# A change to a kernel

A Trainium2 kernel in raw Bass for eight cores. Each change is traced through the code before it is run; then its result is given, and at the end why.

## The inputs

From the reference program:

~~~python
kernel_name = 'mk_sandwich_d1_jaxref_1024_f8de48'
def setup_inputs(seed: int = 0):
    np.random.seed(seed)
    _w = jnp.asarray
    def _L0_attn_setup():
        import math
        import jax, jax.numpy as jnp
        import numpy as np
        NUM_HEAD = 16
        BLOCK_SIZE = 2048
        def get_slopes(n):
            def pow2(n):
                start = 2 ** (-2 ** (-(math.log2(n) - 3)))
                return [start * start ** i for i in range(n)]
            if math.log2(n).is_integer():
                return pow2(n)
            c = 2 ** math.floor(math.log2(n))
            return pow2(c) + get_slopes(2 * c)[0::2][:n - c]
        key = jax.random.key(seed)
        ks = jax.random.split(key, 5)
        B, T, C = (4, 2048, 1024)
        x = jax.random.normal(ks[0], (B, T, C), dtype=jnp.float32)
        Wq = 0.02 * jax.random.normal(ks[1], (C, C), dtype=jnp.float32)
        Wk = 0.02 * jax.random.normal(ks[2], (C, C), dtype=jnp.float32)
        Wv = 0.02 * jax.random.normal(ks[3], (C, C), dtype=jnp.float32)
        Wo = 0.02 * jax.random.normal(ks[4], (C, C), dtype=jnp.float32)
        return {'x': x, 'Wq': Wq, 'Wk': Wk, 'Wv': Wv, 'Wo': Wo}
    _L0_attn_in = _L0_attn_setup()
    def _L0_ffn_setup():
        import jax, jax.numpy as jnp
        import numpy as np
        E = 8
        TOP_K = 2
        LN_EPS = 1e-05
        def _layernorm(x, g, b):
            mu = jnp.mean(x, axis=-1, keepdims=True)
            var = jnp.var(x, axis=-1, keepdims=True)
            return (x - mu) * jax.lax.rsqrt(var + LN_EPS) * g + b
        key = jax.random.key(seed)
        ks = jax.random.split(key, 4)
        B, T, H, HF = (4, 2048, 1024, 2048)
        s_in = 1.0 / np.sqrt(H)
        s_hid = 1.0 / np.sqrt(HF)
        return {'x': jax.random.normal(ks[0], (B, T, H), dtype=jnp.float32), 'ln_g': jnp.ones((H,), dtype=jnp.float32), 'ln_b': jnp.zeros((H,), dtype=jnp.float32), 'rW': jax.random.normal(ks[1], (H, E), dtype=jnp.float32) * s_in, 'rb': jnp.zeros((E,), dtype=jnp.float32), 'W1': jax.random.normal(ks[2], (E, H, HF), dtype=jnp.float32) * s_in, 'b1': jnp.zeros((E, HF), dtype=jnp.float32), 'W2': jax.random.normal(ks[3], (E, HF, H), dtype=jnp.float32) * s_hid, 'b2': jnp.zeros((E, H), dtype=jnp.float32)}
    _L0_ffn_in = _L0_ffn_setup()
    _d = {
        "L0_attn_x": _L0_attn_in["x"],
        "L0_attn_Wq": _L0_attn_in["Wq"],
        "L0_attn_Wk": _L0_attn_in["Wk"],
        "L0_attn_Wv": _L0_attn_in["Wv"],
        "L0_attn_Wo": _L0_attn_in["Wo"],
        "L0_ffn_ln_g": _L0_ffn_in["ln_g"],
        "L0_ffn_ln_b": _L0_ffn_in["ln_b"],
        "L0_ffn_rW": _L0_ffn_in["rW"],
        "L0_ffn_rb": _L0_ffn_in["rb"],
        "L0_ffn_W1": _L0_ffn_in["W1"],
        "L0_ffn_b1": _L0_ffn_in["b1"],
        "L0_ffn_W2": _L0_ffn_in["W2"],
        "L0_ffn_b2": _L0_ffn_in["b2"],
    }
    _x0 = _d["L0_attn_x"]
    _d["L0_attn_x"] = jax.random.normal(jax.random.fold_in(jax.random.key(seed), 1), (8, 2048, 1024), dtype=_x0.dtype)
    del _x0
    return _d
~~~

## The kernel

This version passes the check below. Parts that the changes do not touch are left out, as marked.

~~~python
import math
import contextlib
import numpy as np
import concourse.bass as bass
import concourse.mybir as mybir
from concourse.bass_utils import run_bass_kernel_spmd
F32 = mybir.dt.float32
BF16 = mybir.dt.bfloat16
U8 = mybir.dt.uint8
I32 = mybir.dt.int32
U32 = mybir.dt.uint32
AF = mybir.ActivationFunctionType
ALU = mybir.AluOpType
AX = mybir.AxisListType.X
C = 1024
NH = 16
HD = 64
E = 8
HF = 2048
EPS = 1e-5
BLK = 2048
CCH = C // 128
FCH = HF // 128
RW = 160
RT_COLS = 120
QW = [128, 128, 256, 256] + [512] * 12
def _acol_map(T):
    m = {}
    col = 0
    for h in range(NH):
        qw = QW[h]
        for qb in range(T // qw):
            qe = qb * qw + qw - 1
            for kb in range(qe // 128 + 1):
                m[(h, qb, kb)] = col
                col += 1
    return m, col
AR_A = 0
AR_B = 32768
AR_C = 65536
AR_D = 98304
AR_E = 131072
AR_F = 147456
AR_TOTAL = 163840
def _slopes(n):
    def pow2(m):
        start = 2 ** (-(2 ** (-(math.log2(m) - 3))))
        return [start * start ** i for i in range(m)]
    if math.log2(n).is_integer():
        return pow2(n)
    c = 2 ** math.floor(math.log2(n))
    return pow2(c) + _slopes(2 * c)[0::2][:n - c]
def build_core_program(T=2048):
    assert T == BLK
    TC = T // 128
    QC = T // 512
    THC = TC // 2
    HL = T // 2
    NPAIR_D = 102
    NB = 23
    NCH = 4
    NTAB = E * NCH * 128
    ZROW = 520
    SLOTS = E * BLK
    nc = bass.Bass("TRN2", target_bir_lowering=False)
    x_in = nc.dram_tensor("x", [T, C], F32, kind="ExternalInput").ap()
    Wq = nc.dram_tensor("Wq", [C, C], F32, kind="ExternalInput").ap()
    Wk = nc.dram_tensor("Wk", [C, C], F32, kind="ExternalInput").ap()
    Wv = nc.dram_tensor("Wv", [C, C], F32, kind="ExternalInput").ap()
    Wo = nc.dram_tensor("Wo", [C, C], F32, kind="ExternalInput").ap()
    W1 = nc.dram_tensor("W1", [E, C, HF], F32, kind="ExternalInput").ap()
    W2 = nc.dram_tensor("W2", [E, HF, C], F32, kind="ExternalInput").ap()
    b2v = nc.dram_tensor("b2", [E, C], F32, kind="ExternalInput").ap()
    rWv = nc.dram_tensor("rW", [C, E], F32, kind="ExternalInput").ap()
    lgb = nc.dram_tensor("lgb", [128, 2 * CCH], F32, kind="ExternalInput").ap()
    b1r = nc.dram_tensor("b1r", [E * 128, FCH], F32, kind="ExternalInput").ap()
    rbc = nc.dram_tensor("rbc", [128, E], F32, kind="ExternalInput").ap()
    amap, acols = _acol_map(T)
    alibi_in = nc.dram_tensor("alibi", [128, acols], F32, kind="ExternalInput").ap()
    masks_in = nc.dram_tensor("masks", [128, 4 * 512], BF16, kind="ExternalInput").ap()
    ident_in = nc.dram_tensor("ident", [128, 128], BF16, kind="ExternalInput").ap()
    bcon_in = nc.dram_tensor("bcon", [128, 128], BF16, kind="ExternalInput").ap()
    tri_in = nc.dram_tensor("tri", [128, 256], BF16, kind="ExternalInput").ap()
    rtab_in = nc.dram_tensor("rtab", [128, RT_COLS], F32, kind="ExternalInput").ap()
    idtab_in = nc.dram_tensor("idtab", [128, 17], I32, kind="ExternalInput").ap()
    y_out = nc.dram_tensor("y", [T, C], F32, kind="ExternalOutput").ap()
    x1d = nc.dram_tensor("x1d", [T, C], F32, kind="Internal").ap()
    accd = nc.dram_tensor("accd", [T + 128, C], F32, kind="Internal").ap()
    zsd = nc.dram_tensor("zsd", [SLOTS + 128, ZROW], I32, kind="Internal").ap()
    w1d = nc.dram_tensor("w1d", [NTAB, 4096], BF16, kind="Internal").ap()
    w2d = nc.dram_tensor("w2d", [NTAB, 4096], BF16, kind="Internal").ap()
    groups = []
    n_sc = n_pv = n_mk = 0
    slab_pv = [0, 0, 0, 0]
    for pi in range(NH // 2):
        qw = QW[2 * pi]
        for qb in range(T // qw):
            K = (qb * qw + qw - 1) // 128 + 1
            g = {"pi": pi, "qb": qb, "qw": qw, "qs": qb * qw, "K": K,
                 "score": {}, "slab": {}, "mask": {}, "pv": {}}
            for kb in range(K + 1):
                if kb < K:
                    for hp in range(2):
                        g["slab"][(kb, hp)] = slab_pv[(kb % 2) * 2 + hp]
                        g["score"][(kb, hp)] = n_sc
# ... lines 106 to 115 left out
    G = len(groups)
    es = contextlib.ExitStack()
    with es:
        arena = es.enter_context(nc.sbuf_tensor("arena", [128, AR_TOTAL], U8))
        ar_base = nc.lookup_mloc(arena).addr
        def vt(name, shape, dtype, byte_off):
            return nc.alloc_sbuf_tensor_at(name, shape, dtype, offset=ar_base + byte_off)
# ... lines 123 to 132 left out
        ring = [vt("ring%d" % i, [128, 4096], BF16, AR_B + i * 8192) for i in range(16)]
# ... lines 134 to 145 left out
        lgb_s = es.enter_context(nc.sbuf_tensor("lgb_s", [128, 2 * CCH], F32))
        rbc_s = es.enter_context(nc.sbuf_tensor("rbc_s", [128, E], F32))
        ident_s = es.enter_context(nc.sbuf_tensor("ident_s", [128, 128], BF16))
        bcon_s = es.enter_context(nc.sbuf_tensor("bcon_s", [128, 128], BF16))
        tri_s = es.enter_context(nc.sbuf_tensor("tri_s", [128, 256], BF16))
        rtab_s = es.enter_context(nc.sbuf_tensor("rtab_s", [128, RT_COLS], F32))
        idtab_s = es.enter_context(nc.sbuf_tensor("idtab_s", [128, 17], I32))
        rW_s = es.enter_context(nc.sbuf_tensor("rW_s", [128, CCH * E], F32))
        rWg_s = es.enter_context(nc.sbuf_tensor("rWg_s", [128, CCH * E], BF16))
        b2_s = es.enter_context(nc.sbuf_tensor("b2_s", [8, C], BF16))
        wT_s = es.enter_context(nc.sbuf_tensor("wT_s", [8, 256], BF16))
        zrow = es.enter_context(nc.sbuf_tensor("zrow", [128, 6 * ZROW], I32))
        att = es.enter_context(nc.sbuf_tensor("att", [128, 18048], U8))
# ... lines 159 to 164 left out
        accst = nc.alloc_sbuf_tensor_at("accst", [128, 2 * C], F32, offset=at_base)
        tb = nc.alloc_sbuf_tensor_at("tb", [128, 1024], F32, offset=at_base + 8192)
        lbr_s = nc.alloc_sbuf_tensor_at("lbr_s", [128, CCH * 128], F32, offset=at_base + 11904)
        stF = nc.alloc_sbuf_tensor_at("stF", [128, TC * 24], F32, offset=at_base + 8192)
# ... lines 169 to 171 left out
        b1g = [es.enter_context(nc.sbuf_tensor("b1g%d" % i, [128, FCH], F32)) for i in range(2)]
        stP = es.enter_context(nc.sbuf_tensor("stP", [128, 128], F32))
        st3 = es.enter_context(nc.sbuf_tensor("st3", [128, TC * 40], F32))
        lgS = es.enter_context(nc.sbuf_tensor("lgS", [128, 4 * 64], F32))
        mskS = es.enter_context(nc.sbuf_tensor("mskS", [128, TC * 16], BF16))
        macS = es.enter_context(nc.sbuf_tensor("macS", [128, (TC + 1) * 8], BF16))
        slotF = es.enter_context(nc.sbuf_tensor("slotF", [128, TC * 2], F32))
        slotI = es.enter_context(nc.sbuf_tensor("slotI", [128, TC * 2], I32))
        ebS = es.enter_context(nc.sbuf_tensor("ebS", [128, NB], F32))
        zidx = es.enter_context(nc.sbuf_tensor("zidx", [128, 2 * NB], I32))
        widx = es.enter_context(nc.sbuf_tensor("widx", [128, NCH * NB], I32))
        bidx = es.enter_context(nc.sbuf_tensor("bidx", [128, NB], I32))
        tokI = es.enter_context(nc.sbuf_tensor("tokI", [128, 2 * NB], I32))
        wv = es.enter_context(nc.sbuf_tensor("wv", [128, 4 * NB], F32))
        wsum = es.enter_context(nc.sbuf_tensor("wsum", [128, 2 * NB], F32))
        epsv = es.enter_context(nc.sbuf_tensor("epsv", [128, 1], F32))
        ps = es.enter_context(nc.psum_tensor("ps", [128, 8 * 512], F32))
        PB = [ps[:, i * 512:(i + 1) * 512] for i in range(6)]
        PT = [ps[:, (6 + i) * 512:(7 + i) * 512].bitcast(BF16) for i in range(2)]
        def sem(name):
            return es.enter_context(nc.semaphore(name))
# ... lines 193 to 202 left out
        s_first = [sem("s_first%d" % i) for i in range(8)]
        s_ring = [sem("s_ring%d" % i) for i in range(16)]
        s_sca = [sem("s_scatter0"), sem("s_scatter1")]
        s_accl = [sem("s_acc_load%d" % i) for i in range(8)]
        s_x1l = [sem("s_x1_load%d" % i) for i in range(4)]
# ... lines 208 to 224 left out
        def vgp(pair):
            if pair < NPAIR_D:
                return vgD[:, pair * RW:(pair + 1) * RW]
            p = pair - NPAIR_D
            return vgF[:, p * RW:(p + 1) * RW]
        def pair_rows(dram, tc, lo, hi):
            return dram[tc * 128:(tc + 2) * 128, lo:hi].rearrange("(two p) c -> p two c", p=128)
        def two(tile, lo):
            return tile[:, lo:lo + 2048].rearrange("p (two q) -> p two q", two=2)
        def x1_slot(t):
            return x1_t[:, (t % 8) * C:(t % 8) * C + C]
        def x0_slot(t):
            return x0_t[:, (t % 3) * C:(t % 3) * C + C]
        def st(t, lo, hi):
            return st3[:, t * 40 + lo:t * 40 + hi]
        def zrow_slot(t):
            return zrow[:, (t % 6) * ZROW:(t % 6) * ZROW + ZROW]
        def chunk_view(dram, n):
            return dram[n * 128:(n + 1) * 128, :]
        def ring_of(b, i):
            return (b * 8 + i) % 16
        def sp_program(e):
# ... lines 247 to 282 left out
                                in_=accst[:, (t % 2) * C:(t % 2) * C + C]).then_inc(s_accst[t % 2], 16)
            e.wait_ge(s_o, 2 * (NB - 1))
            for i in range(4):
                e.dma_start(out=x1T[i][:, :].rearrange("p (f q) -> p f q", f=4),
                            in_=x1d[i * 512:(i + 1) * 512, :].rearrange(
                                "(f p) c -> p f c", p=128)).then_inc(s_x1l[i], 16)
            e.wait_ge(s_o, 2 * NB)
            e.wait_ge(s_sca[0], 16 * NB)
            e.wait_ge(s_sca[1], 16 * NB)
            for i in range(8):
                e.dma_start(out=two(accT[i // 2], (i % 2) * 2048),
                            in_=pair_rows(accd, 2 * i, 0, C)).then_inc(s_accl[i], 16)
            for i in range(8):
                e.wait_ge(s_fout, 2 * i + 2)
                e.dma_start(out=pair_rows(y_out, 2 * i, 0, C),
                            in_=two(accT[i // 2], (i % 2) * 2048)).then_inc(s_y, 16)
            e.wait_ge(s_y, 16 * 8)
        def precast(e, n):
            e_, j = n // 8, n % 8
            if n >= 4:
                e.wait_ge(s_pc[n % 4], 16 * (n // 4))
            if j < 4:
                dst = chunk_view(w1d, e_ * NCH + j).rearrange("p (cc f) -> p cc f", cc=CCH)
                src = W1[e_, :, j * 512:(j + 1) * 512].rearrange("(cc p) f -> p cc f", p=128)
            else:
                dst = chunk_view(w2d, e_ * NCH + j - 4).rearrange("p (fc h) -> p fc h", fc=4)
                src = W2[e_, (j - 4) * 512:(j - 3) * 512, :].rearrange("(fc p) h -> p fc h", p=128)
            e.dma_start(out=dst, in_=src).then_inc(s_pc[n % 4], 16)
        def gather_z(e, b):
            if b >= 2:
                e.wait_ge(s_tz, b - 1)
                e.wait_ge(s_meta, b - 1)
            for h in range(2):
                e.indirect_dma_start(
                    out=zg[b % 2][:, h * ZROW:(h + 1) * ZROW], out_offset=None, in_=zsd[:, :],
                    in_offset=bass.IndirectOffsetOnAxis(ap=zidx[:, 2 * b + h:2 * b + h + 1],
                                                        axis=0)).then_inc(s_zg[b % 2], 16)
            if b >= 2:
                e.wait_ge(s_gelu, 16 * (b - 1))
            e.indirect_dma_start(
                out=b1g[b % 2][:, :], out_offset=None, in_=b1r[:, :],
                in_offset=bass.IndirectOffsetOnAxis(ap=bidx[:, b:b + 1], axis=0)).then_inc(s_b1[b % 2], 16)
        def gather_w(e, b, i):
            slot = ring_of(b, i)
            j = i % NCH
            src = w1d if i < NCH else w2d
            e.indirect_dma_start(
                out=ring[slot][:, :], out_offset=None, in_=src[:, :],
                in_offset=bass.IndirectOffsetOnAxis(ap=widx[:, b * NCH + j:b * NCH + j + 1],
                                                    axis=0)).then_inc(s_ring[slot], 16)
        def scatter_o(e, b, h):
            e.wait_ge(s_ev, 2 * b + h + 1)
            if h == 1 or b > 0:
                e.wait_ge(s_sca[1 - h], 16 * (b + h))
            e.indirect_dma_start(
                out=accd[:, :],
                out_offset=bass.IndirectOffsetOnAxis(ap=tokI[:, 2 * b + h:2 * b + h + 1], axis=0),
                in_=ob[h][:, :], in_offset=None, compute_op=ALU.add).then_inc(s_sca[h], 16)
        def pool_program(e):
            e.dma_start(out=rW_s[:, :].rearrange("p (cc e) -> p cc e", cc=CCH),
                        in_=rWv.rearrange("(cc p) e -> p cc e", p=128)).then_inc(s_small, 16)
            e.dma_start(out=b2_s[:, :], in_=b2v[:, :]).then_inc(s_small, 16)
            n = 0
            for wi, Wm in enumerate((Wq, Wk, Wv, Wo)):
                for hf in range(2):
                    if wi == 1 or wi == 2:
                        e.wait_ge(s_qkmm, 32 * (wi - 1) + 16 * (hf + 1))
                    if wi == 3:
                        e.wait_ge(s_vmm, 2 * TC)
                    e.dma_start(out=wsl[hf][:, :].rearrange("p (cc d) -> p cc d", cc=CCH),
                                in_=Wm[:, hf * 512:(hf + 1) * 512].rearrange(
                                    "(cc p) d -> p cc d", p=128)).then_inc(s_w[hf], 16)
                if wi < 3:
                    for k in range(4):
                        precast(e, n)
                        n += 1
            while n < E * 8:
                precast(e, n)
                n += 1
            for t in range(TC):
                e.wait_ge(s_slot, t + 1)
                e.wait_ge(s_zp, t + 1)
                for k in range(2):
                    e.indirect_dma_start(
                        out=zsd[:, :],
                        out_offset=bass.IndirectOffsetOnAxis(ap=slotI[:, 2 * t + k:2 * t + k + 1], axis=0),
                        in_=zrow_slot(t), in_offset=None).then_inc(s_zs[t % 6], 16)
            e.wait_ge(s_zi, 32)
            for i in range(6):
                e.wait_ge(s_zs[i], 32 * ((TC - 1 - i) // 6 + 1))
            for i in range(4):
                e.wait_ge(s_pc[i], 16 * (E * 2))
            e.wait_ge(s_tab, 1)
            gather_z(e, 0)
            e.wait_ge(s_d8, TC)
            e.wait_ge(s_x1st[0], 16 * (TC // 2))
            e.wait_ge(s_x1st[1], 16 * (TC // 2))
            for i in range(4):
                gather_w(e, 1, i)
            gather_z(e, 1)
            for i in range(4, 8):
                gather_w(e, 1, i)
            e.wait_ge(s_accst[0], 16 * (TC // 2))
            e.wait_ge(s_accst[1], 16 * (TC // 2))
            for b in range(NB):
                if b >= 1:
                    scatter_o(e, b - 1, 1)
                if b + 2 < NB:
                    gather_z(e, b + 2)
                    for i in range(4):
                        e.wait_ge(s_h, FCH * b + 4 * i + 4)
                        gather_w(e, b + 2, i)
                scatter_o(e, b, 0)
                if b + 2 < NB:
                    for i in range(4, 8):
                        if i < 7:
                            e.wait_ge(s_w2r, 3 * b + i - 3)
                        else:
                            e.wait_ge(s_o, 2 * b + 2)
                        gather_w(e, b + 2, i)
            scatter_o(e, NB - 1, 1)
        def pe_program(e):
            e.wait_ge(s_const, 16 * 9)
            for tc in range(TC):
                z1 = z1pp[:, (tc % 3) * 1024:(tc % 3) * 1024 + 1024]
                e.wait_ge(s_z0, tc + 1)
                if tc >= 2:
                    e.wait_ge(s_ev0, tc - 1)
                for cc in range(CCH):
                    ins = e.transpose(PT[tc % 2][:, cc * 128:(cc + 1) * 128],
                                      z1[:, cc * 128:(cc + 1) * 128], ident_s[:, :])
                ins.then_inc(s_tr0, 1)
            e.wait_ge(s_small, 32)
            e.wait_ge(s_rwg, 1)
            for cc in range(CCH):
                ins = e.matmul(PB[4][:, 0:E], lbr_s[:, cc * 128:(cc + 1) * 128],
                               rW_s[:, cc * E:(cc + 1) * E], start=(cc == 0), stop=(cc == CCH - 1))
            ins.then_inc(s_rb, 1)
            e.wait_ge(s_ev0, TC)
            for wi in range(2):
                for hf in range(2):
                    e.wait_ge(s_w[hf], 16 * (wi + 1))
                    for dc in range(4):
                        for tp in range(2):
                            n = wi * 16 + hf * 8 + dc * 2 + tp
                            if n >= 2:
                                e.wait_ge(s_qkev, 2 * (n - 1))
                            for cc in range(CCH):
                                lw = wsl[hf][:, cc * 512 + dc * 128:cc * 512 + dc * 128 + 128]
                                for half in range(2):
                                    ts4 = tp * 2 + half
                                    ins = e.matmul(PB[2 * tp + half][:, 0:512], lw,
                                                   Trz1[:, cc * T + ts4 * 512:cc * T + ts4 * 512 + 512],
                                                   start=(cc == 0), stop=(cc == CCH - 1))
                                    if cc == CCH - 1:
                                        ins.then_inc(s_qkmm, 1)
            e.wait_ge(s_ones, 1)
            e.wait_ge(s_rbr, 1)
            for tc in range(TC):
                for ds in range(2):
                    n = 2 * tc + ds
                    if n < 2:
# ... lines 445 to 454 left out
            def bcast(gi):
                g = groups[gi]
                gpar = gi % 2
                for hp in range(2):
                    drow = 64 if hp == 0 else 32
                    rslot = gpar * 2 + hp
                    e.wait_ge(s_rc, 2 * gi + hp + 1)
                    e.wait_ge(s_stg, 2 * gi + hp + 1)
                    lw = bcon_s[drow:drow + 32, :]
                    e.matmul(PB[2 + 2 * gpar + hp][:, 0:g["qw"]], lw,
                             recb_s[drow:drow + 32, rslot * 512:rslot * 512 + g["qw"]],
                             start=True, stop=True, tile_position=(drow, 0)).then_inc(s_bc, 1)
            for gi, g in enumerate(groups):
# ... lines 468 to 471 left out
                for kb in range(K + 1):
                    if kb < K:
                        for hp in range(2):
# ... lines 475 to 477 left out
                            r0 = hp * 64
                            tile = None if hp == 0 else (64, 0)
                            lw = kT[r0:r0 + 64, pi * T + kb * 128:pi * T + kb * 128 + 128]
                            e.matmul(PB[hp][:, 0:qw], lw, qT[r0:r0 + 64, pi * T + qs:pi * T + qs + qw],
                                     start=True, stop=True, tile_position=tile).then_inc(s_sc, 1)
                    if kb >= 1:
                        k = kb - 1
                        for hp in range(2):
                            slot = (k % 2) * 2 + hp
                            if (k, hp) in g["mask"]:
                                e.wait_ge(s_mk, g["mask"][(k, hp)])
# ... lines 489 to 495 left out
                            e.matmul(PB[2 + 2 * gpar + hp][0:mtop, 0:qw], stat,
                                     slabs[:, slot * 512:slot * 512 + qw],
                                     start=(k == 0), stop=(k == K - 1)).then_inc(s_pv, 1)
            bcast(G - 2)
# ... lines 500 to 503 left out
            for i in range(TC + 9):
# ... lines 505 to 514 left out
                if 0 <= t < TC:
# ... lines 516 to 518 left out
                    e.matmul(PB[5][:, 0:8], tri_s[:, 0:128], mskS[:, t * 16:t * 16 + 8],
                             start=True, stop=False)
                    e.matmul(PB[5][:, 0:8], tri_s[:, 128:256], macS[:, t * 8:t * 8 + 8],
                             start=False, stop=True).then_inc(s_rank, 1)
                    e.wait_ge(s_wd, t + 1)
                    if t > 0:
# ... lines 525 to 559 left out
            def transposes(b):
                e.wait_ge(s_zg[b % 2], 32 * (b // 2 + 1))
                if b > 0:
                    e.wait_ge(s_zTev, b)
                for h in range(2):
                    for cc in range(CCH):
                        ins = e.transpose(PT[cc // 4][:, (cc % 4) * 256 + h * 128:(cc % 4) * 256 + h * 128 + 128],
                                          zg[b % 2][:, h * ZROW + cc * 64:h * ZROW + cc * 64 + 64].bitcast(BF16),
                                          ident_s[:, :])
                ins.then_inc(s_tz, 1)
# ... lines 570 to 572 left out
            for b in range(NB):
                e.wait_ge(s_zTev, b + 1)
                for fc in range(FCH):
                    n = FCH * b + fc
                    if fc % 4 == 0:
                        slot = ring_of(b, fc // 4)
                        if b == 0:
                            e.wait_ge(s_first[slot], 16)
                        else:
                            e.wait_ge(s_ring[slot], 16 * ((b + 1) // 2))
                    if n >= 2:
                        e.wait_ge(s_gelu, n - 1)
                    for cc in range(CCH):
                        o = cc * 512 + (fc % 4) * 128
                        ins = e.matmul(PB[4 + fc % 2][:, 0:256], ring[slot][:, o:o + 128],
                                       zT[b % 2][:, cc * 256:(cc + 1) * 256],
                                       start=(cc == 0), stop=(cc == CCH - 1))
# ... lines 590 to 593 left out
                for h in range(2):
                    if b > 0:
                        e.wait_ge(s_ev, 2 * (b - 1) + h + 1)
                    for fc in range(FCH):
                        slot = ring_of(b, 4 + fc // 4)
                        if h == 0 and fc % 4 == 0:
                            if b == 0:
                                e.wait_ge(s_first[slot], 16)
                            else:
                                e.wait_ge(s_ring[slot], 16 * ((b + 1) // 2))
                        for hs in range(2):
                            o = (fc % 4) * 1024 + hs * 512
                            ins = e.matmul(PB[2 * h + hs], hid[b % 2][:, fc * 256 + h * 128:fc * 256 + h * 128 + 128],
                                           ring[slot][:, o:o + 512],
                                           start=(fc == 0), stop=(fc == FCH - 1))
                        if h == 1 and fc % 4 == 3 and fc < 15:
                            ins.then_inc(s_w2r, 1)
                    ins.then_inc(s_o, 1)
        def rsqrt_rows(e, st):
            e.activation(st[:, 14:15], st[:, 13:14], AF.Ln, bias=epsv[:, 0:1], scale=1.0)
            e.drain()
            return e.activation(st[:, 15:16], st[:, 14:15], AF.Exp, bias=0.0, scale=-0.5)
        def act_program(e):
# ... lines 617 to 621 left out
            def stage(gi):
                g = groups[gi]
                gpar = gi % 2
                for hp in range(2):
                    rslot = gpar * 2 + hp
                    r0 = hp * 64
                    e.wait_ge(s_pv, g["pv"][(g["K"] - 1, hp)])
                    if gi >= 2:
                        e.wait_ge(s_ml, 2 * (gi - 2) + hp + 1)
                    e.copy(stg_s[r0:r0 + 64, rslot * 512:rslot * 512 + g["qw"]],
                           PB[2 + 2 * gpar + hp][r0:r0 + 64, 0:g["qw"]]).then_inc(s_stg, 1)
            for gi, g in enumerate(groups):
# ... lines 634 to 636 left out
                for kb in range(g["K"]):
                    for hp in range(2):
                        n = g["score"][(kb, hp)]
                        slot = (kb % 2) * 2 + hp
                        ac = amap[(2 * g["pi"] + hp, g["qb"], kb)]
                        e.wait_ge(s_sc, n + 1)
                        if g["slab"][(kb, hp)] > 0:
                            e.wait_ge(s_pv, g["slab"][(kb, hp)])
                        e.activation(slabs[:, slot * 512:slot * 512 + qw], PB[hp][:, 0:qw], AF.Exp,
                                     bias=alibi_s[:, ac:ac + 1], scale=0.125).then_inc(s_ex, 1)
            stage(G - 2)
# ... lines 648 to 705 left out
        def row_stats(e, buf, st):
            e.drain()
            e.bn_stats(st[:, 0:6], buf[:, 0:512])
            e.bn_stats(st[:, 6:12], buf[:, 512:1024])
            e.drain()
            return e.bn_aggr(st[:, 12:14], st[:, 0:12])
        def bc(ap, lo, hi, n):
            return ap[:, lo:hi].unsqueeze(2).to_broadcast([128, hi - lo, n])
        def bc_mid(ap, lo, hi, n):
            return ap[:, lo:hi].unsqueeze(1).to_broadcast([128, n, hi - lo])
        def tables(e):
            n_e, nblk, cumi, cume = tb[:, 0:8], tb[:, 8:16], tb[:, 16:24], tb[:, 24:32]
            big = tb[:, 64:64 + NB * 8].rearrange("p (b e) -> p b e", e=8)
            big2 = tb[:, 256:256 + NB * 8].rearrange("p (b e) -> p b e", e=8)
            cb, nb_, j256 = tb[:, 448:448 + NB], tb[:, 472:472 + NB], tb[:, 496:496 + NB]
            v1 = tb[:, 520:520 + 2 * NB].rearrange("p (b h) -> p b h", h=2)
            v2 = tb[:, 568:568 + 2 * NB].rearrange("p (b h) -> p b h", h=2)
            v3 = tb[:, 616:616 + NB]
            e.tensor_copy(n_e, PB[5][:, 0:8])
            e.drain()
            c64 = tb[:, 64:128].rearrange("p (e j) -> p e j", j=8)
            e.tensor_tensor(c64, bc(tb, 0, 8, 8), rtab_s[:, 16:80].rearrange("p (e j) -> p e j", j=8), ALU.is_gt)
            e.drain()
            e.tensor_reduce(nblk, c64, AX, ALU.add)
            e.drain()
            e.tensor_scalar(nblk, nblk, 1.0, None, ALU.max)
            e.drain()
            e.tensor_tensor_scan(cumi, rtab_s[:, 80:88], nblk, 0.0, ALU.mult, ALU.add)
            e.drain()
            e.tensor_sub(cume, cumi, nblk)
            e.tensor_tensor(big, bc(rtab_s, 88, 88 + NB, 8), bc_mid(tb, 16, 24, NB), ALU.is_ge)
            e.drain()
            e.tensor_reduce(ebS[:, :], big, AX, ALU.add)
            e.drain()
            e.tensor_tensor(big, bc(ebS, 0, NB, 8), bc_mid(rtab_s, 0, 8, NB), ALU.is_equal)
            e.drain()
            e.tensor_tensor(big2, big, bc_mid(tb, 24, 32, NB), ALU.mult)
            e.tensor_tensor(big, big, bc_mid(tb, 0, 8, NB), ALU.mult)
            e.drain()
            e.tensor_reduce(cb, big2, AX, ALU.add)
            e.tensor_reduce(nb_, big, AX, ALU.add)
            e.drain()
            e.tensor_sub(j256, rtab_s[:, 88:88 + NB], cb)
            e.drain()
            e.tensor_scalar(j256, j256, 256.0, None, ALU.mult)
            e.tensor_scalar(v3, ebS[:, :], float(BLK), None, ALU.mult)
            e.drain()
            e.tensor_tensor(v1, bc(tb, 496, 496 + NB, 2), bc_mid(rtab_s, 111, 113, NB), ALU.add)
            e.drain()
            e.tensor_tensor(v2, v1, bc(tb, 472, 472 + NB, 2), ALU.is_lt)
            e.tensor_tensor(v1, v1, bc(tb, 616, 616 + NB, 2), ALU.add)
            e.drain()
            e.tensor_scalar(v1, v1, rtab_s[:, 113:114], None, ALU.subtract)
            e.drain()
            e.tensor_tensor(v1, v1, v2, ALU.mult)
            e.drain()
            e.tensor_scalar(zidx[:, :], tb[:, 520:520 + 2 * NB], rtab_s[:, 113:114], None, ALU.add)
            e.tensor_scalar(v3, ebS[:, :], 7.0, None, ALU.min)
            e.drain()
            e.tensor_scalar(bidx[:, :], v3, 128.0, rtab_s[:, 118:119], ALU.mult, ALU.add)
            e.tensor_scalar(v3, v3, float(NCH * 128), None, ALU.mult)
            e.drain()
            e.tensor_tensor(widx[:, :].rearrange("p (b j) -> p b j", j=NCH), bc(tb, 616, 616 + NB, NCH),
                            bc_mid(rtab_s, 114, 114 + NCH, NB), ALU.add)
            return e.drain()
        def dve_program(e):
            e.memset(epsv[:, :], EPS)
            e.memset(recf_s[:, :], 0.0)
            e.memset(recb_s[:, :], 0.0)
            e.memset(macS[:, 0:8], 0.0)
            e.memset(zrow[:, :].bitcast(F32), 0.0)
            e.drain().then_inc(s_init, 1)
            e.wait_ge(s_const, 16 * 9)
            e.memset(zrow_slot(5)[:, 513:515].bitcast(F32), -1.0)
            e.tensor_copy(zrow_slot(5)[:, 512:513], idtab_s[:, 16:17])
            e.drain().then_inc(s_zin, 1)
            e.wait_ge(s_small, 32)
            e.tensor_tensor(rWg_s[:, :].rearrange("p (cc e) -> p cc e", e=E),
                            rW_s[:, :].rearrange("p (cc e) -> p cc e", e=E), bc(lgb_s, 0, CCH, E), ALU.mult)
            e.tensor_copy(lbr_s[:, :].rearrange("p (cc q) -> p cc q", q=128), bc(lgb_s, CCH, 2 * CCH, 128))
            e.drain().then_inc(s_rwg, 1)
            def evac0(tc):
                e.wait_ge(s_tr0, tc + 1)
                dst = Trz1[:, 0:CCH * T].rearrange(
                    "p (cc t) -> p cc t", cc=CCH)[:, :, tc * 128:(tc + 1) * 128]
                e.tensor_copy(dst, PT[tc % 2][:, 0:1024].rearrange(
                    "p (cc q) -> p cc q", cc=CCH)).then_inc(s_ev0, 1)
            for tc in range(TC):
                xb = xpp[:, (tc % 4) * 1024:(tc % 4) * 1024 + 1024]
                sp = stP[:, (tc % 2) * 64:(tc % 2) * 64 + 18]
                e.wait_ge(s_x[(tc // 2) % 2], 16 * (tc // 4 + 1))
                row_stats(e, xb, sp).then_inc(s_st0, 1)
                e.wait_ge(s_rs0, tc + 1)
                if tc >= 3:
                    e.wait_ge(s_tr0, tc - 2)
                e.tensor_scalar(z1pp[:, (tc % 3) * 1024:(tc % 3) * 1024 + 1024], xb,
                                sp[:, 12:13], sp[:, 15:16], ALU.subtract, ALU.mult).then_inc(s_z0, 1)
                if tc >= 2:
                    evac0(tc - 2)
            evac0(TC - 2)
            evac0(TC - 1)
            e.wait_ge(s_rb, 1)
            e.tensor_add(rbc_s[:, :], rbc_s[:, :], PB[4][:, 0:E])
            e.drain().then_inc(s_rbr, 1)
# ... lines 810 to 849 left out
            def normalise(gi):
                g = groups[gi]
                qw = g["qw"]
                gpar = gi % 2
                for hp in range(2):
                    rslot = gpar * 2 + hp
                    r0 = hp * 64
                    o = g["pi"] * T + g["qs"]
                    e.wait_ge(s_bc, 2 * gi + hp + 1)
                    e.tensor_mul(TrAttn[r0:r0 + 64, o:o + qw], stg_s[r0:r0 + 64, rslot * 512:rslot * 512 + qw],
                                 PB[2 + 2 * gpar + hp][r0:r0 + 64, 0:qw]).then_inc(s_ml, 1)
            for gi, g in enumerate(groups):
# ... lines 862 to 866 left out
                for kb in range(g["K"]):
                    for hp in range(2):
                        if (kb, hp) in g["mask"]:
                            slot = (kb % 2) * 2 + hp
                            oi = (kb * 128 - g["qs"]) // 128
                            slab = slabs[:, slot * 512:slot * 512 + qw]
                            e.wait_ge(s_ex, g["score"][(kb, hp)] + 1)
                            e.tensor_mul(slab, slab,
# ... lines 875 to 878 left out
            for i in range(TC + 9):
                t = i - 4
                if 0 <= t < TC:
                    e.wait_ge(s_a3, t + 1)
                    e.tensor_scalar(st(t, 38, 40), st(t, 33, 35), st(t, 37, 38), None,
                                    ALU.mult).then_inc(s_d3b, 1)
                t = i - 3
                if 0 <= t < TC:
                    e.wait_ge(s_a2, t + 1)
                    e.tensor_scalar(st(t, 34, 35), st(t, 30, 31), -1.0, st(t, 33, 34), ALU.mult, ALU.mult)
                    e.tensor_scalar(st(t, 35, 36), st(t, 31, 32), st(t, 33, 34), st(t, 33, 34),
                                    ALU.mult, ALU.mult)
                    e.drain().then_inc(s_d3, 1)
                t = i - 2
                if 0 <= t < TC:
# ... lines 894 to 899 left out
                    e.scalar_tensor_tensor(x1_slot(t), ps[:, 0:1024], st(t, 15, 16), x0_slot(t),
                                           ALU.mult, ALU.add).then_inc(s_x1, 1)
                    e.tensor_scalar(st(t, 16, 17), st(t, 12, 13), st(t, 15, 16), None, ALU.mult)
                    e.drain()
                    e.bn_stats(st(t, 18, 24), x1_slot(t)[:, 0:512])
# ... lines 905 to 908 left out
                if 0 <= t < TC:
# ... lines 910 to 912 left out
                    e.scalar_tensor_tensor(accst[:, (t % 2) * C:(t % 2) * C + C], x1_slot(t), st(t, 33, 34),
                                           ps[:, 1024:2048], ALU.mult, ALU.add).then_inc(s_d8, 1)
                t = i - 7
                if 0 <= t < TC:
# ... lines 917 to 925 left out
                    e.tensor_copy(lg[:, 24:26], lg[:, 16:18].bitcast(U32))
                    e.tensor_scalar(lg[:, 28:29], lg[:, 27:28], 1.0, None, ALU.add)
                    e.drain()
                    e.tensor_scalar(lg[:, 32:40], rtab_s[:, 0:8], lg[:, 24:25], None, ALU.is_equal)
                    e.tensor_scalar(lg[:, 40:48], rtab_s[:, 0:8], lg[:, 25:26], None, ALU.is_equal)
                    e.reciprocal(lg[:, 29:30], lg[:, 28:29])
                    e.drain()
                    e.tensor_add(msk, lg[:, 32:40], lg[:, 40:48]).then_inc(s_mask, 1)
                    e.tensor_mul(lg[:, 30:31], lg[:, 27:28], lg[:, 29:30])
                    e.drain()
                    e.tensor_scalar(lg[:, 32:40], lg[:, 32:40], lg[:, 29:30], None, ALU.mult)
                    e.tensor_add(macS[:, (t + 1) * 8:(t + 2) * 8], macS[:, t * 8:(t + 1) * 8], msk)
                    e.tensor_copy(zf[:, 1:3], lg[:, 24:26])
                    e.drain()
                    e.scalar_tensor_tensor(mskS[:, t * 16 + 8:t * 16 + 16], lg[:, 40:48], lg[:, 30:31],
                                           lg[:, 32:40], ALU.mult, ALU.add).then_inc(s_wd, 1)
                    e.tensor_copy(zf[:, 3:5], lg[:, 29:31])
                    e.tensor_copy(zrow_slot(t)[:, 512:513], idtab_s[:, t:t + 1])
# ... lines 944 to 946 left out
                    for k in range(2):
                        e.scalar_tensor_tensor(lg[:, 56:64], rtab_s[:, 0:8], lg[:, 24 + k:25 + k],
                                               lg[:, 48:56], ALU.is_equal, ALU.mult,
                                               accum_out=slotF[:, 2 * t + k:2 * t + k + 1])
                        e.drain()
# ... lines 952 to 978 left out
            def affine(b):
# ... lines 980 to 982 left out
                for cc in range(CCH):
                    e.tensor_scalar(zT[b % 2][:, cc * 256:(cc + 1) * 256],
                                    PT[cc // 4][:, (cc % 4) * 256:(cc % 4) * 256 + 256],
                                    lgb_s[:, cc:cc + 1], lgb_s[:, CCH + cc:CCH + cc + 1],
                                    ALU.mult, ALU.add)
                e.drain().then_inc(s_zTev, 1)
                zf = zg[b % 2][:, :].rearrange("p (h r) -> p h r", h=2)[:, :, 512:517].bitcast(F32)
                w1_, w2_ = wv[:, 4 * b:4 * b + 2], wv[:, 4 * b + 2:4 * b + 4]
                e.scalar_tensor_tensor(w1_, zf[:, :, 1:2].squeeze(2), ebS[:, b:b + 1], zf[:, :, 3:4].squeeze(2),
                                       ALU.is_equal, ALU.mult)
                e.scalar_tensor_tensor(w2_, zf[:, :, 2:3].squeeze(2), ebS[:, b:b + 1], zf[:, :, 4:5].squeeze(2),
                                       ALU.is_equal, ALU.mult)
                e.tensor_copy(tokI[:, 2 * b:2 * b + 2], zf[:, :, 0:1].squeeze(2).bitcast(I32))
                e.drain()
# ... lines 997 to 999 left out
            for b in range(NB):
                if b + 1 < NB:
                    affine(b + 1)
                for h in range(2):
                    e.wait_ge(s_o, 2 * b + h + 1)
                    if b > 0:
                        e.wait_ge(s_sca[h], 16 * b)
                    e.tensor_scalar(ob[h][:, :], ps[:, h * 1024:(h + 1) * 1024], wsum[:, 2 * b + h:2 * b + h + 1],
                                    None, ALU.mult).then_inc(s_ev, 1)
            for i in range(TC + 2):
                t = i - 2
                if 0 <= t < TC:
# ... lines 1012 to 1014 left out
                    e.scalar_tensor_tensor(sf[:, 16:17], sf[:, 12:13], sf[:, 15:16], st(t, 16, 17),
                                           ALU.mult, ALU.add)
                    e.wait_ge(s_ftmp, t + 1)
                    if t % 4 == 0:
# ... lines 1019 to 1024 left out
                    sf = stF[:, t * 24:(t + 1) * 24]
                    a = accT[t // 4][:, (t % 4) * C:(t % 4) * C + C]
                    if t % 2 == 0:
                        e.wait_ge(s_accl[t // 2], 16)
                    row_stats(e, a, sf).then_inc(s_fst, 1)
        block.sync(sp_program)
        block.gpsimd(pool_program)
        block.tensor(pe_program)
        block.scalar(act_program)
        block.vector(dve_program)
    return nc
def _host_consts(T):
    import ml_dtypes
    BF = ml_dtypes.bfloat16
    TC = T // 128
    sl = np.asarray(_slopes(NH), dtype=np.float32)
    amap, ncol = _acol_map(T)
    karr = np.arange(BLK, dtype=np.float32) - np.float32(BLK - 1)
    bias_ref = (sl[:, None] * karr[None, :]).astype(np.float32)
    alibi = np.zeros((128, ncol), np.float32)
    for (h, qb, kb), col in amap.items():
        qw = QW[h]
        qcen = qb * qw + qw // 2
        ks = kb * 128
        alibi[:, col] = (bias_ref[h, ks:ks + 128].astype(np.float64)
                         - np.float64(bias_ref[h, qcen])).astype(np.float32)
    masks = np.zeros((128, 4 * 512), np.float32)
    p = np.arange(128, dtype=np.float32)
    j = np.arange(512, dtype=np.float32)
    for oi in range(4):
        masks[:, oi * 512:(oi + 1) * 512] = (oi * 128 + p[:, None]) <= j[None, :]
    ident = np.eye(128, dtype=np.float32)
    bcon = np.zeros((128, 128), np.float32)
    bcon[32, :] = 1.0
    bcon[64, :] = 1.0
    tri = np.ones((128, 256), np.float32)
    tri[:, 0:128] = p[:, None] < p[None, :]
    rtab = np.zeros((128, RT_COLS), np.float32)
    rtab[:, 0:8] = np.arange(8)
    rtab[:, 8:16] = BLK * np.arange(8)
    rtab[:, 16:80] = np.tile(256.0 * np.arange(8), 8)
    rtab[:, 80:88] = 1.0
    rtab[:, 88:111] = np.arange(23)
    rtab[:, 111] = p
    rtab[:, 112] = p + 128
    rtab[:, 113] = E * BLK + p
    for j4 in range(4):
        rtab[:, 114 + j4] = j4 * 128 + p
    rtab[:, 118] = p
    idtab = (np.arange(17, dtype=np.int32)[None, :] * 128 + np.arange(128, dtype=np.int32)[:, None])
    return {
        "tri": tri.astype(BF),
        "rtab": rtab,
        "idtab": np.ascontiguousarray(idtab.astype(np.int32)),
        "alibi": alibi,
        "masks": masks.astype(BF),
        "ident": ident.astype(BF),
        "bcon": bcon.astype(BF),
    }
def kernel(L0_attn_x, L0_attn_Wq, L0_attn_Wk, L0_attn_Wv, L0_attn_Wo,
           L0_ffn_ln_g, L0_ffn_ln_b, L0_ffn_rW, L0_ffn_rb, L0_ffn_W1,
           L0_ffn_b1, L0_ffn_W2, L0_ffn_b2):
    T = 2048
    x = np.ascontiguousarray(np.asarray(L0_attn_x, dtype=np.float32))
    consts = _host_consts(T)
    lg = np.asarray(L0_ffn_ln_g, np.float32).reshape(CCH, 128).T
    lb = np.asarray(L0_ffn_ln_b, np.float32).reshape(CCH, 128).T
    lgb = np.ascontiguousarray(np.concatenate([lg, lb], axis=1))
    b1rr = np.ascontiguousarray(
        np.asarray(L0_ffn_b1, np.float32).reshape(E, FCH, 128).transpose(0, 2, 1).reshape(E * 128, FCH))
    rbc = np.ascontiguousarray(np.broadcast_to(np.asarray(L0_ffn_rb, np.float32), (128, E)))
    common = {
        "Wq": np.ascontiguousarray(L0_attn_Wq, np.float32),
        "Wk": np.ascontiguousarray(L0_attn_Wk, np.float32),
        "Wv": np.ascontiguousarray(L0_attn_Wv, np.float32),
        "Wo": np.ascontiguousarray(L0_attn_Wo, np.float32),
        "W1": np.ascontiguousarray(L0_ffn_W1, np.float32),
        "W2": np.ascontiguousarray(L0_ffn_W2, np.float32),
        "b2": np.ascontiguousarray(L0_ffn_b2, np.float32),
        "rW": np.ascontiguousarray(L0_ffn_rW, np.float32),
        "lgb": lgb, "b1r": b1rr, "rbc": rbc,
        "alibi": consts["alibi"], "masks": consts["masks"],
        "ident": consts["ident"], "bcon": consts["bcon"],
        "tri": consts["tri"], "rtab": consts["rtab"], "idtab": consts["idtab"],
    }
    nc = build_core_program(T)
    in_maps = [dict(common, x=np.ascontiguousarray(x[c])) for c in range(8)]
    res = run_bass_kernel_spmd(nc, in_maps, core_ids=list(range(8)))
    return np.stack([np.asarray(res.results[c]["y"]) for c in range(8)], axis=0)
~~~

## The check

Each version is built for the chip and then run in the instruction-level simulator with its race detector on. The run must end, and the outputs must be finite and agree with the reference within bounds. A version can fail by a data race, a semaphore race, a deadlock, NaN or inf, wrong values, a read of memory that it has not written, or a refusal by the build. The simulator fills memory that was never written with NaN and refuses most reads of bytes that still belong to an earlier tile.

## Change 1, to the kernel above

~~~diff
--- before.py
+++ after.py
@@ -332,8 +332,8 @@
                                                     axis=0)).then_inc(s_ring[slot], 16)
         def scatter_o(e, b, h):
             e.wait_ge(s_ev, 2 * b + h + 1)
-            if h == 1 or b > 0:
-                e.wait_ge(s_sca[1 - h], 16 * (b + h))
+            if b > 0:
+                e.wait_ge(s_sca[1 - h], 16 * b)
             e.indirect_dma_start(
                 out=accd[:, :],
                 out_offset=bass.IndirectOffsetOnAxis(ap=tokI[:, 2 * b + h:2 * b + h + 1], axis=0),
~~~

### Trace

1. The diff has one hunk, in `scatter_o`. The guard `if h == 1 or b > 0` becomes `if b > 0`, and the threshold on `s_sca[1 - h]` goes from `16 * (b + h)` to `16 * b`. Touched: the wait on `s_sca[0]`/`s_sca[1]` ahead of the indirect accumulate into `accd`, with sources `ob[h]` and `tokI`. No shapes or indices change.

2. Issue order on the Pool queue comes from `pool_program`: at b=0, `scatter_o(e, 0, 0)`; at b=1, `scatter_o(e, 0, 1)` then `scatter_o(e, 1, 0)`; and so on, closing with `scatter_o(e, NB - 1, 1)`. The sequence is (0,0), (0,1), (1,0), (1,1), ..., (22,0), (22,1).

3. Old waits by hand. (0,1): h=1, waits `s_sca[0] >= 16`, so (0,0) has landed. (1,0): waits `s_sca[1] >= 16`, so (0,1) has landed. (1,1): waits `s_sca[0] >= 32`, so (1,0) has landed. Each scatter waited for its immediate predecessor.

4. New waits by hand. (0,0): none, as before. (0,1): none now. (1,0): `s_sca[1] >= 16`, unchanged. (1,1): `s_sca[0] >= 16`, which only covers (0,0), not (1,0). Middle, (11,1): `s_sca[0] >= 176`, which covers (0..10,0), while (11,0) raises it to 192. Last, (22,1): `s_sca[0] >= 352`, while (22,0) makes 368. So every h=1 scatter has lost the wait on the h=0 scatter of its own block.

5. Does another wait supply that order? The first candidate is `e.wait_ge(s_ev, 2 * b + h + 1)`. For (0,1) it asks for `s_ev >= 2`, incremented by the Vector `tensor_scalar` into `ob[1]`. That engine waits `s_o >= 2*b + h + 1` and, for b > 0, `s_sca[h] >= 16 * b`. For h=1 the latter is `s_sca[1] >= 16 * b`, that is, (b-1,1); nothing on (b,0). No order there.

6. Next candidate, work between the two on Pool. After (b,0) come `gather_w(e, b + 2, i)` for i=4..7 with waits on `s_w2r` and `s_o >= 2*b+2`; then scatter (b,1) in the next trip. `s_o` is incremented by matmuls; its waits include `s_ev` for block b-1 and `s_ring`/`s_first`. The matmul chain of block b does not wait on `s_sca` of (b,0). Vector's `ob[0]` write of block b+1 does wait `s_sca[0] >= 16*(b+1)`, but it raises `s_ev` to 2b+3, whereas (b,1) needs only 2b+2. The chain misses by one.

7. Does program order on one queue suffice? The Trainium skill's DMA page says that two DMAs through the same engine are not ordered in their writes, and that an accumulating DMA reads its destination and writes it later, so another accumulate landing in between is lost; the completion semaphore is the ordering. Both scatters write through `out=accd[:, :]` with `compute_op=ALU.add`.

8. Could the two touch different rows? `tokI[:, 2*b]` and `tokI[:, 2*b+1]` come from the two 128-slot halves of one block of a single expert: `v1` adds `rtab_s[:, 111:113]`, p and p+128. One expert receives a token at most once, since `msk` adds two distinct top-2 positions, so real tokens in (b,0) and (b,1) are disjoint. Padding slots are redirected: `zidx` becomes `E * BLK + p` where `v2` is 0. These rows, SLOTS..SLOTS+127 of `zsd`, are apparently the fill row whose id is `idtab_s[:, 16:17]` = 2048+p, the dump rows of `accd` (T + 128 rows).

9. So do dump rows coincide? A block with at most 128 valid entries has its whole second half padded, and any partly filled first half also writes 2048+p for some p. Take 100 valid: half 0 pads p=100..127, half 1 pads every p, and both hit rows 2148..2175. With NB = 23 and 4096 assignments (at least 16 blocks), trailing blocks beyond the used ones are wholly padding, ebS = 8, so both halves hit all 2048+p rows. That overlap is real on such blocks. The final load, `pair_rows(accd, 2 * i, 0, C)`, reads only rows below 2048, so values in `y` do not suffer.

10. What of a detector that works on the declared `accd[:, :]`? Either granularity finds an unordered pair: whole tensor at (0,0)/(0,1), or rows at padded blocks. Is the (0,0) scatter in flight when (0,1) issues? Between them stand four gathers gated on `s_w2r` and `s_o`, about time, not order.

11. Semaphore counts: `s_sca[0]` and `s_sca[1]` still reach 16*23 each; the sp waits `16 * NB` are reachable. Each semaphore's increments stay ordered, (b,h) after (b-1,h), because `s_ev` for block b follows Vector's `s_sca[h] >= 16*b`. No deadlock and no ambiguous wait.

12. Forecast: no hang, and output rows likely right, but paired accumulates into `accd` are unordered in every block. The first expected failure is a data race on `accd` between (b,0) and (b,1).

Verdict before the run: it fails with a data race (chance of passing: 12 in 100).

### Result

The version failed with a data race.

~~~text
RaceCondition: Single-core race (core 0)
READ(accd) without proper synchronization with prior op WRITE(accd) that updates s_scatter0 to 112, but this READ only waited on s_scatter0 >= 96. Both are SDMA packets (numbered per (queue, engine) ring, over the whole run, in the order their producers registered them): prior is packet #205 on SWDGE queue 0 (qPoolDynamic) engine 8; current is packet #210 on SWDGE queue 0 (qPoolDynamic) engine 8: same ring (engine 8), but no packet from #205 up to (not including) #210 carries DMB, and a bit on the later packet itself orders nothing before it. Remedy: DMB on the earlier packet (or one between t [cut]
Prior Instruction I-832 :  PL DMACopy out=[dt.float32@accd_set:[[1024, 2176], [1, 1024]]] in=[dt.float32@ob0_49_set:[[1024, 128], [1, 1024]], dt.int32@tokI_set+12:[[46, 128], [1, 1]], R[Pool_last_index]] queue=qPoolDynamic mode=Copy oob_is_err=True cce_op=AluOpType.add single_packet=False ant_dge_precooked=False  update:S[s_scatter0]+=16
Current Instruction I-848 :  PL DMACopy out=[dt.float32@accd_set:[[1024, 2176], [1, 1024]]] in=[dt.float32@ob1_50_set:[[1024, 128], [1, 1024]], dt.int32@tokI_set+13:[[46, 128], [1, 1]], R[Pool_last_index]] queue=qPoolDynamic mode=Copy oob_is_err=True cce_op=AluOpType.add single_packet=False ant_dge_precooked=False  update:S[s_scatter1]+=16
~~~

## Trying a fix

Step 9 found this. `tokI_set+12` and `tokI_set+13` are block 6, halves 0 and 1; half 0 brings `s_scatter0` to 112, while half 1 waits only for 96. The new threshold `16 * b` exposes their common dump rows, so each half needs its own.

~~~diff
--- before.py
+++ after.py
@@ -86,5 +86,5 @@
     y_out = nc.dram_tensor("y", [T, C], F32, kind="ExternalOutput").ap()
     x1d = nc.dram_tensor("x1d", [T, C], F32, kind="Internal").ap()
-    accd = nc.dram_tensor("accd", [T + 128, C], F32, kind="Internal").ap()
+    accd = nc.dram_tensor("accd", [T + 256, C], F32, kind="Internal").ap()
     zsd = nc.dram_tensor("zsd", [SLOTS + 128, ZROW], I32, kind="Internal").ap()
     w1d = nc.dram_tensor("w1d", [NTAB, 4096], BF16, kind="Internal").ap()
@@ -206,4 +206,5 @@
         s_accl = [sem("s_acc_load%d" % i) for i in range(8)]
         s_x1l = [sem("s_x1_load%d" % i) for i in range(4)]
+        s_dumpz = sem("s_dumpz")
         s_y = sem("s_y_store")
         s_init, s_st0, s_rs0, s_z0 = sem("s_init"), sem("s_st0"), sem("s_rs0"), sem("s_z0")
@@ -343,4 +344,8 @@
                         in_=rWv.rearrange("(cc p) e -> p cc e", p=128)).then_inc(s_small, 16)
             e.dma_start(out=b2_s[:, :], in_=b2v[:, :]).then_inc(s_small, 16)
+            e.wait_ge(s_init, 1)
+            e.dma_start(out=accd[T + 128:T + 256, :],
+                        in_=zrow[:, 0:C].bitcast(F32)).then_inc(s_dumpz, 16)
+            e.wait_ge(s_dumpz, 16)
             n = 0
             for wi, Wm in enumerate((Wq, Wk, Wv, Wo)):
@@ -995,4 +1000,12 @@
                 e.tensor_copy(tokI[:, 2 * b:2 * b + 2], zf[:, :, 0:1].squeeze(2).bitcast(I32))
                 e.drain()
+                d0 = stP[:, 18 + 2 * b:19 + 2 * b]
+                d1 = stP[:, 19 + 2 * b:20 + 2 * b]
+                e.tensor_copy(d0, tokI[:, 2 * b + 1:2 * b + 2])
+                e.drain()
+                e.tensor_scalar(d1, d0, float(T), 128.0, ALU.is_ge, ALU.mult)
+                e.drain()
+                e.tensor_add(tokI[:, 2 * b + 1:2 * b + 2], d0, d1)
+                e.drain()
                 e.tensor_add(wsum[:, 2 * b:2 * b + 2], w1_, w2_)
                 e.drain().then_inc(s_meta, 1)
~~~

Half 1 padding moves from rows 2048..2175 to 2176..2303, and real tokens are disjoint within a block, so the unordered pair shares no row. `stP` columns 18..63 are unused in the printed code. The new rows are zeroed and waited for before the weight loads. Risks are a left-out line that relies on the old height of `accd`, and a detector that compares whole tensors; the silence about blocks 0 to 5 speaks against the latter. Chance of passing: 77 in 100.

The patched version passed the check.

The run confirms that the check accepts half 0 and half 1 unordered once their padding rows differ; it was not run on a chip. The patch cures the fault for the check and keeps the change whole. It gives up 128 more rows of `accd`, a zeroing DMA with its wait, and extra Vector work per block. No run tested the zeroing or `stP` alone. Restoring the half 1 wait in `scatter_o` would be another place to mend.

## Why change 1 failed

The deciding rule comes from the Trainium skill's DMA page and from the ring rule: on one ring a later packet's read is not ordered after an earlier packet's write, and nothing is ordered across engines. Two accumulates that share a row therefore need an order between them, which in this kernel the completion count gives. Before the change the threshold `16 * (b + h)` supplied it, since each scatter waited for its immediate predecessor. Scatters that share no row need no such wait.

The final loads of `accd` do not read the padding rows, and real tokens are disjoint within a block.

On a chip. Only the checker objects to this; by the code and the pages no harm to the result on a chip follows (not run).

The trace in hindsight. The forecast was right. Steps 4, 6 and 9 decided it: the lost wait, the chain that misses (b,0) by one, and the dump rows that both halves write. Recounted: (11,1) waits 176 against 192, (22,1) 352 against 368, both correct.

Of the two granularities that step 10 weighs, "whole tensor at (0,0)/(0,1)" is not borne out. The reported pair is (6,0)/(6,1), although both instructions print the whole of `accd`. The patched version leaves the waits of `scatter_o` as the change wrote them and passes with separate padding rows, which fits a check by rows. Step 6's general "After (b,0) come `gather_w(e, b + 2, i)`" fails for b=21 and 22, where `b + 2 < NB` is false.

Step 6's list of matmul waits and step 8's fill row rest partly on left-out lines.

To carry over. When a wait between accumulating DMAs into one tensor is loosened, recount which predecessor each threshold now covers and which rows, padding included, the unordered pair shares, because the shared queue does not order them while the full completion count does.
